# A change to a kernel

A Trainium2 kernel in raw Bass. Each change is traced through the code before it is run; then its result is given, and at the end why.

## The inputs

From the reference program:

~~~python
kernel_name = 'mk_prb_d1_jaxref_r8_3fcf5b'
~~~

The reference program's inputs, by name, type and shape:

~~~text
L0_attn_x: float32 [2, 512, 512]
L0_attn_Wq: float32 [4096, 512]
L0_attn_Wk: float32 [1024, 512]
L0_attn_Wv: float32 [1024, 512]
L0_attn_Wo: float32 [512, 4096]
L0_ffn_router_w: float32 [512, 16]
L0_ffn_router_b: float32 [16]
L0_ffn_router_bias: float32 [16]
L0_ffn_ew1: float32 [16, 512, 128]
L0_ffn_eb1: float32 [16, 128]
L0_ffn_ew2: float32 [16, 512, 128]
L0_ffn_eb2: float32 [16, 128]
L0_ffn_ew3: float32 [16, 128, 512]
L0_ffn_eb3: float32 [16, 512]
L0_ffn_sw1: float32 [512, 256]
L0_ffn_sb1: float32 [256]
L0_ffn_sw2: float32 [512, 256]
L0_ffn_sb2: float32 [256]
L0_ffn_sw3: float32 [256, 512]
L0_ffn_sb3: float32 [512]
~~~

## The kernel

This version passes the check below. Parts that the changes do not touch are left out, as marked.

~~~python
from contextlib import ExitStack
import numpy as np
import concourse.bass as bass
from concourse import mybir
F32 = mybir.dt.float32
F32R = mybir.dt.float32r
BF16 = mybir.dt.bfloat16
ALU = mybir.AluOpType
ACT = mybir.ActivationFunctionType
AX_X = mybir.AxisListType.X
P = 128
B, T, D = 2, 512, 512
TB = T // P
NB = B * TB
HC = D // P
HEADS, KV = 32, 8
G = HEADS // KV
E, GROUPS, TOPG, TOPK = 16, 4, 2, 2
EG = E // GROUPS
SLOTS = E + 2
PAIRS = SLOTS // 2
EPS = 1e-5
BIG = 3.0e38
MASKED = -1.0e38
TR_BANKS, ROUTE_BANK, GATE_BANKS = (5, 6), 7, (4, 5)
LT_BANKS = (3, 4)
UP_BANKS, LIN_BANKS, DOWN_BANKS = (0, 1), (2, 3), (4, 5, 6, 7)
B3_BANKS = UP_BANKS + LIN_BANKS
S_BANKS, PROJ_BANK, OUT_BANK, PT_BANKS, OT_BANK = (0, 1, 2), 3, 4, (5, 6), 7
FIRST_Q_BANKS, FIRST_KV_BANKS, FIRST_KT_BANK = (3, 0, 1, 2), (4, 5), 6
SHARE = [((0, 1), (2, 3)), ((0, 1), (2, 3)), ((0,), (1,), (2,), (3,)), ((0,), (1,), (2,), (3,))]
HALVES = [((0,), (1,)), ((0,), (1,)), ((0, 1), (2, 3)), ((0, 1), (2, 3))]
USES = 12
USE0 = [0, 2, 4, 8]
TRS = 10
TR0 = [0, 1, 3, 6]
Q_SLOT, Q_ORDER = (4, 0, 1, 3), (1, 2, 4, 6)
K_SLOT, K_ORDER, V_SLOT, V_ORDER = 2, 3, 4, 5
def wait_count(eng, sem, value):
    if not isinstance(value, int) or value > 0:
        eng.wait_ge(sem, value)
def count(per_step, g, b, k):
    return (2 * per_step) * g + (per_step * b + k)
def block_before(g, b, i, n=1):
    i -= n
    return (g, b, i) if i >= 0 else (g, 0, i + TB) if b else (g - 1, 1, i + TB)
def build(nc, x, wq, wk, wv, wo, experts, eb3, router_w, router_b, router_bias,
          q_cos, q_sin, k_rot, out):
    gate_rows = nc.dram_tensor("gate_rows", (E, B * T), F32).ap()
    xt = x.rearrange("(n p) d -> n p d", p=P)
    ot = out.rearrange("(n p) d -> n p d", p=P)
    with ExitStack() as ctx:
        def sb(name, shape, dt=F32, stack=ctx):
            return stack.enter_context(nc.sbuf_tensor(name, shape, dt))
        def sem(name):
            return ctx.enter_context(nc.semaphore(name))
# ... lines 57 to 62 left out
        bank = [ctx.enter_context(nc.psum_tensor(f"bank{i}", [P, 512], F32)) for i in range(8)]
        raw = sb("raw", [P, 5, D])
# ... lines 65 to 86 left out
        before = sb("before", [P, E, E], stack=early)
# ... lines 88 to 102 left out
        qc = sb("qc", [P, T])
        qs = sb("qs", [P, T])
        kr = sb("kr", [P, TB, 3, 64])
        wo_hi = sb("wo_hi", [P, G, D], F32R)
        wo_lo = sb("wo_lo", [P, G, D], F32R)
# ... lines 108 to 113 left out
        rot = sb("rot", [P, 3, T])
# ... lines 115 to 142 left out
        raw_in = [sem(f"raw_in{s}") for s in range(5)]
        w_hi_ok, w_split, wo_hi_ok, wo_split = sem("w_hi_ok"), sem("w_split"), sem("wo_hi_ok"), sem("wo_split")
# ... lines 145 to 149 left out
        oT_hi_ok, oT_split, o_psum, o_added = (sem(n) for n in ("oT_hi_ok", "oT_split", "o_psum", "o_added"))
# ... lines 151 to 153 left out
        EXPERTS_DONE = NB
        @block.sync
        def _(sp):
            def load(slot, src):
                sp.dma_start(raw[:, slot, :], src).then_inc(raw_in[slot], 16)
            for n in range(NB):
                sp.dma_start(y[:, n, :], xt[n]).then_inc(x_in[n], 16)
# ... lines 161 to 184 left out
            sp.wait_ge(b3_added, EXPERTS_DONE)
            sp.dma_start(qc[:, :], q_cos).then_inc(tables_in, 16)
            sp.dma_start(qs[:, :], q_sin).then_inc(tables_in, 16)
            sp.dma_start(kr[:, :, :, :], k_rot).then_inc(tables_in, 16)
            def key_head(g, more):
                def row(t, n):
                    return t[bass.ds(n, 1), :, :].rearrange("a p n -> (a p) n")
                for c, order in enumerate((Q_ORDER[1], Q_ORDER[2], K_ORDER, Q_ORDER[3])):
                    sp.wait_ge(w_split, 6 * g + order)
                    load(c, row(wo, G * g + c))
                if more:
                    sp.wait_ge(w_split, 6 * g + V_ORDER)
                    load(Q_SLOT[0], row(wq, G * g + G))
                    sp.wait_ge(wo_split, 4 * g + 1)
                    load(Q_SLOT[1], row(wq, G * g + (G + 1)))
                    sp.wait_ge(wo_split, 4 * g + 3)
                    load(Q_SLOT[2], row(wq, G * g + (G + 2)))
                    load(K_SLOT, row(wk, g + 1))
                    sp.wait_ge(wo_split, 4 * g + 4)
                    load(Q_SLOT[3], row(wq, G * g + (G + 3)))
                    sp.wait_ge(w_split, 6 * g + (6 + Q_ORDER[0]))
                    load(V_SLOT, row(wv, g + 1))
# ... lines 207 to 214 left out
        def _(pool):
# ... lines 216 to 228 left out
            def split(hi, lo, src, hi_ok, lo_ok, n):
                nc.gpsimd.tensor_scalar(hi, src, 1.0, 1.0, ALU.mult, ALU.mult).then_inc(hi_ok, 1)
                pool.wait_ge(hi_ok, n)
                nc.gpsimd.tensor_tensor(lo, src, hi.bitcast(F32), ALU.subtract).then_inc(lo_ok, 1)
            def expert_weights(q):
                for s in range(2):
# ... lines 235 to 251 left out
            def add_q(g, b, h):
                pool.wait_ge(q_turned, count(4, g, b, h + 1))
                wait_count(pool, q_split, count(4, g, b, h))
                nc.gpsimd.tensor_tensor(rot[:, 2, :], rot[:, 0, :], rot[:, 1, :], ALU.add).then_inc(q_summed, 1)
            def add_k(g, b, i):
                pool.wait_ge(k_turned, count(2, g, b, i + 1))
                nc.gpsimd.tensor_tensor(ksum[:, 2 * i:2 * i + 2, :], krot[:, 0], krot[:, 1], ALU.add)\
                    .then_inc(k_summed, 1)
            def split_q(g, h, used):
                wait_count(pool, q_psum, used)
                pool.wait_ge(raw_in[Q_SLOT[h]], 32 * g + 16)
                pool.sem_inc(pool_free, 1)
                split(wq_hi[:, h, :], wq_lo[:, h, :], raw[:, Q_SLOT[h], :], w_hi_ok, w_split, 6 * g + Q_ORDER[h])
            def split_kv(g, kv, used):
                slot, order = ((K_SLOT, K_ORDER), (V_SLOT, V_ORDER))[kv]
                wait_count(pool, kv_psum, used)
                pool.wait_ge(raw_in[slot], 32 * g + (16, 32)[kv])
                pool.sem_inc(pool_free, 1)
                src = raw[:, slot, :].rearrange("p (c o) -> p c o", c=HC)
                split(wkv_hi[:, :, kv, :], wkv_lo[:, :, kv, :], src, w_hi_ok, w_split, 6 * g + order)
            def normalise(g, b, i):
                pool.wait_ge(rsum_ok, count(4, g, b, i + 1))
                pool.sem_inc(pool_free, 1)
                for h in range(G):
                    row = prob[:, i % 2, h, 0:P * (i + 1)]
                    last = nc.gpsimd.tensor_scalar(row, row, rsum[:, G * i + h:G * i + h + 1], 1.0, ALU.mult, ALU.mult)
                last.then_inc(prob_ok, 1)
# ... lines 279 to 318 left out
        def _(act):
            act.wait_ge(var_ready, 1)
            nc.scalar.activation(lnt[:, 1, :], lnt[:, 0, :], ACT.Sqrt).then_inc(std_ready, 1)
            for n in range(B * HC):
                c, b = n % HC, n // HC
                act.wait_ge(xT_psum, n + 1)
                nc.scalar.activation(xT_hi[:, c, b * T:(b + 1) * T], bank[TR_BANKS[n % 2]][:, :], ACT.Copy)\
                    .then_inc(xT_hi_ok, 1)
            act.wait_ge(lT_psum, 1)
            for j in range(B):
                last = nc.scalar.activation(lT[:, j * T:(j + 1) * T], bank[LT_BANKS[j]][0:E, :], ACT.Copy)
            last.then_inc(lT_copied, 1)
            act.wait_ge(shifted_ok, 1)
            nc.scalar.activation(score, score, ACT.Exp).then_inc(exp_ok, 1)
            def gates_in_rows():
                act.wait_ge(gT_psum, 1)
                for j in range(2):
                    last = nc.scalar.activation(gT[:, j * T:(j + 1) * T], bank[GATE_BANKS[j]][:, :], ACT.Copy)
                last.then_inc(gT_copied, 1)
            def pair(q):
                for t in range(4):
                    s, b = t % 2, t // 2
                    act.wait_ge(up_psum, 4 * q + (t + 1))
                    wait_count(act, h_ok, 4 * q + (t - 1))
                    nc.scalar.activation(act_out[:, t % 2, :], bank[UP_BANKS[t % 2]][:, :], ACT.Silu,
                                         bias=ebias[:, s, 0:1]).then_inc(silu_ok, 1)
                    act.wait_ge(h_ok, 4 * q + (t + 1))
                    nc.scalar.activation(h_hi[:, s, b, :], hid[:, t % 2, :], ACT.Copy).then_inc(h_hi_ok, 1)
            pair(0)
            gates_in_rows()
            with act.Fori(1, PAIRS) as q:
                pair(q)
            act.wait_ge(b3_added, EXPERTS_DONE)
            def hi_q(g, b, h):
                act.wait_ge(q_summed, count(4, g, b, h + 1))
                nc.scalar.activation(q_hi[:, b, h, :], rot[:, 2, :], ACT.Copy).then_inc(q_hi_ok, 1)
            def hi_v(g, b, i, at=PROJ_BANK):
                act.wait_ge(k_turned, count(2, g, b, i + 1))
                if i == 0:
                    wait_count(act, pv_done, count(TRS, g, b, TR0[TB - 1] + 2 - 2 * TRS))
                src = bank[at].rearrange("p (n k o) -> p n k o", n=2, k=2)[:, :, 1, :]
                nc.scalar.activation(v_hi[:, b, 2 * i:2 * i + 2, :], src, ACT.Copy).then_inc(v_hi_ok, 1)
            def hi_kT(g, b, at=PROJ_BANK):
                act.wait_ge(kT_psum, count(1, g, b, 1))
                nc.scalar.activation(kT_hi[:, b, :], bank[at][:, :], ACT.Copy).then_inc(kT_hi_ok, 1)
            def exps(g, b, i, m):
                use = USE0[i] + m
                act.wait_ge(max_ok, count(USES, g, b, use + 1))
                for k, h in enumerate(SHARE[i][m]):
                    col = slice(G * i + h, G * i + h + 1)
                    last = nc.scalar.activation(prob[:, i % 2, h, 0:P * (i + 1)],
                                                bank[S_BANKS[use % 3]][:, 256 * k:256 * k + P * (i + 1)], ACT.Exp,
                                                bias=nmax[:, col], accum_out=psum_row[:, col])
                last.then_inc(exps_ok, 1)
            def hi_oT(pg, pb, pi):
                act.wait_ge(pv_done, count(TRS, pg, pb, TR0[pi] + pi + 1))
                wait_count(act, o_psum, count(4, pg, pb, pi - 1))
                nc.scalar.activation(oT_hi[:, pi % 2], bank[OT_BANK].rearrange("p (h t) -> p h t", h=G), ACT.Copy)\
                    .then_inc(oT_hi_ok, 1)
            def hi_pT(g, b, n):
                act.wait_ge(pT_psum, count(TRS, g, b, n + 1))
                wait_count(act, pv_done, count(TRS, g, b, n - 1))
                nc.scalar.activation(pT_hi[:, n % 2, :], bank[PT_BANKS[n % 2]][:, :], ACT.Copy).then_inc(pT_hi_ok, 1)
            hi_v(0, 0, 0, FIRST_KV_BANKS[0])
            hi_q(0, 0, 0)
            hi_v(0, 0, 1, FIRST_KV_BANKS[1])
            hi_q(0, 0, 1)
            hi_kT(0, 0, FIRST_KT_BANK)
            hi_q(0, 0, 2)
            hi_q(0, 0, 3)
            def slot(g, b, i, more, begun):
                following = (g, 1) if b == 0 else (g + 1, 0)
                feeds = more or b == 0
                last = block_before(g, b, i)
                values = [last[:2] + (TR0[last[2]] + j,) for j in range(last[2] + 1)] if begun else []
                if i == 0 and begun:
                    hi_q(g, b, TB - 1)
                for part in HALVES[i][0]:
                    exps(g, b, i, part)
                for v in values[:2]:
                    hi_pT(*v)
                for part in HALVES[i][1]:
                    exps(g, b, i, part)
                if feeds and i:
                    hi_q(*following, i - 1)
                for v in values[2:]:
                    hi_pT(*v)
                if feeds and i < 2:
                    hi_v(*following, i)
                if feeds and i == 2:
                    hi_kT(*following)
                if begun:
                    hi_oT(*last)
                if b == 0 and i == 1:
                    wait_count(act, o_psum, 8 * g)
                    for c in range(G):
                        act.wait_ge(raw_in[c], 32 * g + 32)
                        nc.scalar.activation(wo_hi[:, c, :], raw[:, c, :], ACT.Copy).then_inc(wo_hi_ok, 1)
            def key_head(g, more, first=False):
                for n in range(B * TB):
                    slot(g, n // TB, n % TB, more, n > 0 or not first)
            key_head(0, True, first=True)
            with act.Fori(1, KV - 1) as g:
                key_head(g, True)
            key_head(KV - 1, False)
            for j in range(TB):
                hi_pT(KV - 1, 1, TR0[TB - 1] + j)
            hi_oT(KV - 1, 1, TB - 1)
        @block.vector
        def _(dve):
            done = [0]
            def link(ins):
                done[0] += 1
                ins.then_inc(chain, 1)
                dve.wait_ge(chain, done[0])
# ... lines 434 to 443 left out
            var, std, inv, tmp = (lnt[:, k, :] for k in range(4))
            nc.vector.tensor_scalar(var, mv[:, :, 1], EPS, None, ALU.add).then_inc(var_ready, 1)
            dve.wait_ge(std_ready, 1)
            link(nc.vector.reciprocal(inv, std))
            link(nc.vector.tensor_tensor(tmp, inv, inv, ALU.mult))
            link(nc.vector.tensor_tensor(tmp, tmp, var, ALU.mult))
            link(nc.vector.tensor_scalar(tmp, tmp, -0.5, 1.5, ALU.mult, ALU.add))
            link(nc.vector.tensor_tensor(inv, inv, tmp, ALU.mult))
            for n in range(NB):
                nc.vector.tensor_scalar(xn[:, n, :], y[:, n, :], mv[:, n, 0:1], inv[:, n:n + 1],
                                        ALU.subtract, ALU.mult).then_inc(xn_ready, 1)
            dve.wait_ge(small_in, 64)
            link(nc.vector.tensor_copy(rw_hi[:, :, :], rw[:, :, :]))
            nc.vector.tensor_tensor(rw_lo[:, :, :], rw[:, :, :], rw_hi[:, :, :].bitcast(F32), ALU.subtract)\
                .then_inc(rw_ok, 1)
            link(nc.vector.tensor_copy(b3_hi[:, :], b3[:, :]))
            link(nc.vector.tensor_tensor(b3_lo[:, :], b3[:, :], b3_hi[:, :].bitcast(F32), ALU.subtract))
            for n in range(B * HC):
# ... lines 462 to 464 left out
                nc.vector.tensor_tensor(xT_lo[:, c, span], bank[TR_BANKS[n % 2]][:, :], xT_hi[:, c, span].bitcast(F32),
                                        ALU.subtract).then_inc(xT_ok, 1)
            def hidden(q, t):
                s, b = t % 2, t // 2
# ... lines 469 to 475 left out
                nc.vector.scalar_tensor_tensor(h, bank[LIN_BANKS[t % 2]][:, :], ebias[:, s, 1:2],
                                               gate[:, s, b * T:(b + 1) * T], ALU.add, ALU.mult).then_inc(lin_ok, 1)
                dve.wait_ge(lin_ok, 4 * q + (t + 1))
                dve.wait_ge(silu_ok, 4 * q + (t + 1))
                nc.vector.tensor_tensor(h, h, act_out[:, t % 2, :], ALU.mult).then_inc(h_ok, 1)
                dve.wait_ge(h_hi_ok, 4 * q + (t + 1))
                nc.vector.tensor_tensor(h_lo[:, s, b, :], h, h_hi[:, s, b, :].bitcast(F32), ALU.subtract)\
                    .then_inc(h_split, 1)
            def over_blocks(row):
                return row.unsqueeze(1).broadcast_to([P, NB, E])
            def over_experts(col):
                return col.unsqueeze(2).broadcast_to([P, NB, E])
# ... lines 488 to 490 left out
            link(nc.vector.tensor_reduce(red[:, 0, :], score, AX_X, ALU.max))
            nc.vector.tensor_tensor(score, score, over_experts(red[:, 0, :]), ALU.subtract).then_inc(shifted_ok, 1)
            dve.wait_ge(exp_ok, 1)
            link(nc.vector.tensor_reduce(red[:, 1, :], score, AX_X, ALU.add))
            link(nc.vector.reciprocal(red[:, 2, :], red[:, 1, :]))
            link(nc.vector.tensor_tensor(score, score, over_experts(red[:, 2, :]), ALU.mult))
            link(nc.vector.tensor_tensor(score, score, over_blocks(rb[:, 1, :]), ALU.add))
            def top(result, v, n, k, between=lambda t: None):
                v_i = v.unsqueeze(3).broadcast_to([P, NB, n, n])
                v_j = v.unsqueeze(2).broadcast_to([P, NB, n, n])
                more, same = beat[:, 0, :, 0:n, 0:n], beat[:, 1, :, 0:n, 0:n]
                link(nc.vector.tensor_tensor(more, v_j, v_i, ALU.is_gt))
                link(nc.vector.tensor_tensor(same, v_j, v_i, ALU.is_equal))
                between(1)
                link(nc.vector.tensor_tensor(same, same, before[:, 0:n, 0:n].unsqueeze(1).broadcast_to([P, NB, n, n]),
                                             ALU.mult))
                link(nc.vector.tensor_tensor(more, more, same, ALU.add))
                between(2)
                link(nc.vector.tensor_reduce(result, more, AX_X, ALU.add))
                link(nc.vector.tensor_scalar(result, result, float(k), None, ALU.is_lt))
            dve.wait_ge(consts, 8)
            in_groups = score.rearrange("p n (g e) -> p n g e", g=GROUPS)
            link(nc.vector.tensor_reduce(grp[:, 0], in_groups, AX_X, ALU.max))
            top(grp[:, 1], grp[:, 0], GROUPS, TOPG)
            link(nc.vector.tensor_scalar(grp[:, 2], grp[:, 1], -1.0, BIG, ALU.add, ALU.mult))
            masked_groups = masked.rearrange("p n (g e) -> p n g e", g=GROUPS)
            link(nc.vector.tensor_tensor(masked_groups, in_groups,
                                         grp[:, 1].unsqueeze(3).broadcast_to([P, NB, GROUPS, EG]), ALU.mult))
            link(nc.vector.tensor_tensor(masked_groups, masked_groups,
                                         grp[:, 2].unsqueeze(3).broadcast_to([P, NB, GROUPS, EG]), ALU.add))
            hidden(0, 0)
            top(chosen, masked, E, TOPK, between=lambda t: hidden(0, t))
            nc.vector.tensor_tensor(gates[:, :, 0:E], score, chosen, ALU.mult).then_inc(gates_ok, 1)
            def add_down(q, b):
                for k in range(TB):
                    n = TB * b + k
                    dve.wait_ge(down_psum, 8 * q + (n + 1))
                    nc.vector.tensor_tensor(y[:, n, :], y[:, n, :], bank[DOWN_BANKS[n % 4]][:, :], ALU.add)\
                        .then_inc(down_added, 1)
            hidden(0, 3)
            add_down(0, 0)
            with dve.Fori(1, PAIRS) as q:
                hidden(q, 0)
                hidden(q, 1)
                add_down(q - 1, 1)
                hidden(q, 2)
                hidden(q, 3)
                add_down(q, 0)
            link(nc.vector.tensor_copy(gT_hi[:, :], gT[:, :]))
            nc.vector.tensor_tensor(gT_lo[:, :], gT[:, :], gT_hi[:, :].bitcast(F32), ALU.subtract).then_inc(gT_ok, 1)
            add_down(PAIRS - 1, 1)
            for n in range(NB):
                dve.wait_ge(b3_psum, n + 1)
                nc.vector.tensor_tensor(y[:, n, :], y[:, n, :], bank[B3_BANKS[n % 4]][:, :], ALU.add)\
                    .then_inc(b3_added, 1)
            dve.wait_ge(tables_in, 48)
            def turn_q(g, b, h, at=PROJ_BANK, between=lambda: None):
                q = bank[at]
                dve.wait_ge(q_psum, count(4, g, b, h + 1))
                wait_count(dve, q_summed, count(4, g, b, h))
                nc.vector.tensor_tensor(rot[:, 0, :], q[:, :], qc[:, :], ALU.mult)
                between()
                nc.vector.tensor_tensor(rot[0:64, 1, :], q[64:128, :], qs[64:128, :], ALU.mult)
                nc.vector.tensor_tensor(rot[64:128, 1, :], q[0:64, :], qs[0:64, :], ALU.mult).then_inc(q_turned, 1)
            def lo_q(g, b, h):
                dve.wait_ge(q_hi_ok, count(4, g, b, h + 1))
                nc.vector.tensor_tensor(q_lo[:, b, h, :], rot[:, 2, :], q_hi[:, b, h, :].bitcast(F32), ALU.subtract)\
                    .then_inc(q_split, 1)
            def turn_k(g, b, i, at=PROJ_BANK):
                k = bank[at].rearrange("p (n k f o) -> p n k f o", n=2, k=2, f=2)[:, :, 0]
                table = kr[:, 2 * i:2 * i + 2]
                one, two = (krot[:, m].rearrange("p n (f o) -> p n f o", f=2) for m in range(2))
                dve.wait_ge(kv_psum, count(2, g, b, i + 1))
                wait_count(dve, k_summed, count(2, g, b, i))
                nc.vector.tensor_tensor(one, k, table[:, :, 0:1, :].broadcast_to([P, 2, 2, 64]), ALU.mult)
                nc.vector.tensor_tensor(two[:, :, 0, :], k[:, :, 1, :], table[:, :, 1, :], ALU.mult)
                nc.vector.tensor_tensor(two[:, :, 1, :], k[:, :, 0, :], table[:, :, 2, :], ALU.mult)\
                    .then_inc(k_turned, 1)
            def lo_v(g, b, i, at=PROJ_BANK):
                src = bank[at].rearrange("p (n k o) -> p n k o", n=2, k=2)[:, :, 1, :]
                dve.wait_ge(v_hi_ok, count(2, g, b, i + 1))
                nc.vector.tensor_tensor(v_lo[:, b, 2 * i:2 * i + 2, :], src, v_hi[:, b, 2 * i:2 * i + 2, :].bitcast(F32),
                                        ALU.subtract).then_inc(v_split, 1)
            def lo_kT(g, b, at=PROJ_BANK):
                dve.wait_ge(kT_hi_ok, count(1, g, b, 1))
                nc.vector.tensor_tensor(kT_lo[:, b, :], bank[at][:, :], kT_hi[:, b, :].bitcast(F32),
                                        ALU.subtract).then_inc(kT_split, 1)
            def maxima(g, b, i, m):
                heads = SHARE[i][m]
                use, k = USE0[i] + m, len(heads)
                s = bank[S_BANKS[use % 3]][:, :].rearrange("p (k s) -> p k s", k=k)[:, :, 0:P * (i + 1)]
                dve.wait_ge(s_psum, count(USES, g, b, use + 1))
                col = G * i + heads[0]
                nc.vector.tensor_reduce(nmax[:, col:col + k], s, AX_X, ALU.max, negate=True).then_inc(max_ok, 1)
            def inverse_sums(g, b, i):
                dve.wait_ge(exps_ok, count(USES, g, b, USE0[i] + len(SHARE[i])))
                nc.vector.reciprocal(rsum[:, G * i:G * i + G], psum_row[:, G * i:G * i + G]).then_inc(rsum_ok, 1)
            def lo_oT(pg, pb, pi):
                dve.wait_ge(oT_hi_ok, count(4, pg, pb, pi + 1))
                nc.vector.tensor_tensor(oT_lo[:, pi % 2], bank[OT_BANK].rearrange("p (h t) -> p h t", h=G),
                                        oT_hi[:, pi % 2].bitcast(F32), ALU.subtract).then_inc(oT_split, 1)
            def add_out(pg, pb, pi):
                dve.wait_ge(o_psum, count(4, pg, pb, pi + 1))
                n = TB * pb + pi
                nc.vector.tensor_tensor(y[:, n, :], y[:, n, :], bank[OUT_BANK][:, :], ALU.add).then_inc(o_added, 1)
            def lo_pT(g, b, n):
                dve.wait_ge(pT_hi_ok, count(TRS, g, b, n + 1))
                nc.vector.tensor_tensor(pT_lo[:, n % 2, :], bank[PT_BANKS[n % 2]][:, :],
                                        pT_hi[:, n % 2, :].bitcast(F32), ALU.subtract).then_inc(pT_split, 1)
            turn_k(0, 0, 0, FIRST_KV_BANKS[0])
            turn_q(0, 0, 0, FIRST_Q_BANKS[0])
            lo_v(0, 0, 0, FIRST_KV_BANKS[0])
            turn_k(0, 0, 1, FIRST_KV_BANKS[1])
            lo_q(0, 0, 0)
            turn_q(0, 0, 1, FIRST_Q_BANKS[1])
            lo_v(0, 0, 1, FIRST_KV_BANKS[1])
            lo_q(0, 0, 1)
            turn_q(0, 0, 2, FIRST_Q_BANKS[2])
            lo_kT(0, 0, FIRST_KT_BANK)
            lo_q(0, 0, 2)
            turn_q(0, 0, 3, FIRST_Q_BANKS[3])
            lo_q(0, 0, 3)
            def slot(g, b, i, more, begun, begun2):
                following = (g, 1) if b == 0 else (g + 1, 0)
                feeds = more or b == 0
                last = block_before(g, b, i)
                values = [last[:2] + (TR0[last[2]] + j,) for j in range(last[2] + 1)] if begun else []
                ahead = list(HALVES[i][0])
                if feeds and i:
                    if i == 1:
                        turn_q(*following, i - 1)
                    else:
                        turn_q(*following, i - 1, between=lambda: maxima(g, b, i, ahead.pop(0)))
                if i == 0 and begun:
                    lo_q(g, b, TB - 1)
                for part in ahead:
                    maxima(g, b, i, part)
                for v in values[:2]:
                    lo_pT(*v)
                for part in HALVES[i][1]:
                    maxima(g, b, i, part)
                if feeds and i:
                    lo_q(*following, i - 1)
                for v in values[2:3]:
                    lo_pT(*v)
                if feeds and i < 2:
                    turn_k(*following, i)
                for v in values[3:]:
                    lo_pT(*v)
                inverse_sums(g, b, i)
                if feeds and i < 2:
                    lo_v(*following, i)
                if feeds and i == 2:
                    lo_kT(*following)
                if begun:
                    lo_oT(*last)
                if feeds and i == 3:
                    turn_q(*following, i)
                if begun2:
                    add_out(*block_before(g, b, i, 2))
                if b == 0 and i == 1:
                    for c in range(G):
                        dve.wait_ge(wo_hi_ok, 4 * g + (c + 1))
                        nc.vector.tensor_tensor(wo_lo[:, c, :], raw[:, c, :], wo_hi[:, c, :].bitcast(F32),
                                                ALU.subtract).then_inc(wo_split, 1)
            def key_head(g, more, first=False):
                for n in range(B * TB):
                    slot(g, n // TB, n % TB, more, n > 0 or not first, n > 1 or not first)
            key_head(0, True, first=True)
            with dve.Fori(1, KV - 1) as g:
                key_head(g, True)
            key_head(KV - 1, False)
            for j in range(TB):
                lo_pT(KV - 1, 1, TR0[TB - 1] + j)
            add_out(KV - 1, 1, TB - 2)
            lo_oT(KV - 1, 1, TB - 1)
            add_out(KV - 1, 1, TB - 1)
        @block.tensor
        def _(pe):
            def product(dst, terms, stop=True):
                for k, (a_hi, a_lo, c_hi, c_lo) in enumerate(terms):
                    nc.tensor.matmul(dst, a_lo, c_hi, start=k == 0, stop=False)
                    nc.tensor.matmul(dst, a_hi, c_lo, start=False, stop=False)
                    last = nc.tensor.matmul(dst, a_hi, c_hi, start=False, stop=stop and k == len(terms) - 1)
                return last
            pe.wait_ge(consts, 8)
# ... lines 677 to 692 left out
            def logits_by_token():
                pe.wait_ge(lT_copied, 1)
                for n in range(NB):
                    last = nc.tensor.transpose(bank[ROUTE_BANK][:, n * E:(n + 1) * E], lT[:, n * P:(n + 1) * P],
                                               ident[0:E, 0:E])
                last.then_inc(logits_ok, 1)
            def gates_in_rows():
                pe.wait_ge(gates_ok, 1)
                for n in range(NB):
                    last = nc.tensor.transpose(bank[GATE_BANKS[n // TB]][:, n % TB * P:(n % TB + 1) * P],
                                               gates[:, n, :], ident[:, :])
                last.then_inc(gT_psum, 1)
            def output_biases():
                pe.wait_ge(gT_ok, 1)
                pe.wait_ge(silu_ok, 4 * PAIRS)
                pe.wait_ge(lin_ok, 4 * PAIRS)
                for n in range(NB):
                    cols = slice(n * P, (n + 1) * P)
                    wait_count(pe, b3_added, n - 3)
                    product(bank[B3_BANKS[n % 4]][:, :],
                            [(gT_hi[:, cols], gT_lo[:, cols], b3_hi[:, :], b3_lo[:, :])]).then_inc(b3_psum, 1)
            def up(q, t):
                s, b = t % 2, t // 2
                span = slice(b * T, (b + 1) * T)
                if b == 0:
                    pe.wait_ge(ew_split, 6 * q + (2 + 2 * s))
                wait_count(pe, silu_ok, 4 * q + (t - 1))
                wait_count(pe, lin_ok, 4 * q + (t - 1))
                for m, banks in enumerate((UP_BANKS, LIN_BANKS)):
                    last = product(bank[banks[t % 2]][:, :],
                                   [(ew_hi[:, s, m, c * P:(c + 1) * P], ew_lo[:, s, m, c * P:(c + 1) * P],
                                     xT_hi[:, c, span], xT_lo[:, c, span]) for c in range(HC)])
                last.then_inc(up_psum, 1)
            def down(q, b):
                pe.wait_ge(h_split, 4 * q + (2 * b + 2))
                if b == 0:
                    pe.wait_ge(ew_split, 6 * q + 6)
                for k in range(TB):
                    n = TB * b + k
                    wait_count(pe, down_added, 8 * q + (n - 3))
                    cols = slice(k * P, (k + 1) * P)
                    product(bank[DOWN_BANKS[n % 4]][:, :],
                            [(h_hi[:, s, b, cols], h_lo[:, s, b, cols], ew_hi[:, s, 2, :], ew_lo[:, s, 2, :])
                             for s in range(2)]).then_inc(down_psum, 1)
# ... lines 737 to 753 left out
            output_biases()
            def project_q(g, b, h, c, weights, at=None):
                span = slice(b * T, (b + 1) * T)
                if c == 0 and weights:
# ... lines 758 to 769 left out
                if c == HC - 1:
                    last.then_inc(q_psum, 1)
            def project_kv(g, b, i, k, weights, at=None):
                if weights and k == 0:
                    pe.wait_ge(w_split, 6 * g + V_ORDER)
                if at is None and k == 0:
                    pe.wait_ge(q_turned, count(4, g, b, i))
                n = TB * b + 2 * i + k
                cols = slice(n * P, (n + 1) * P)
                last = product(bank[PROJ_BANK if at is None else at][:, k * 2 * P:(k + 1) * 2 * P],
                               [(xT_hi[:, c, cols], xT_lo[:, c, cols],
                                 wkv_hi[:, c].rearrange("p k o -> p (k o)"),
                                 wkv_lo[:, c].rearrange("p k o -> p (k o)")) for c in range(HC)])
                if k == 1:
                    last.then_inc(kv_psum, 1)
            def transpose_k(g, b, at=None):
                if at is None:
                    pe.wait_ge(q_turned, count(4, g, b, 2))
                pe.wait_ge(k_summed, count(2, g, b, 2))
                for k in range(TB):
                    last = nc.tensor.transpose(bank[PROJ_BANK if at is None else at][:, k * P:(k + 1) * P], ksum[:, k, :], ident[:, :])
                last.then_inc(kT_psum, 1)
            def scores(g, b, i, half):
                if i == 0:
                    pe.wait_ge(kT_split, count(1, g, b, 1))
                    pe.wait_ge(q_split, count(4, g, b, (2, 4)[half]))
                width = max(256, P * (i + 1))
                cols = slice(i * P, (i + 1) * P)
                for m in HALVES[i][half]:
                    use = USE0[i] + m
                    wait_count(pe, exps_ok, count(USES, g, b, use - 2))
                    for k, h in enumerate(SHARE[i][m]):
                        s = bank[S_BANKS[use % 3]]
                        product(s[:, 256 * k:256 * k + width],
                                [(q_hi[:, b, h, cols], q_lo[:, b, h, cols], kT_hi[:, b, 0:width], kT_lo[:, b, 0:width])],
                                stop=False)
                        diagonal = 256 * k + P * i
                        last = nc.tensor.matmul(s[:, diagonal:diagonal + P], ident16[:, :], causal[:, :],
                                                start=False, stop=True)
                    last.then_inc(s_psum, 1)
            def transpose_p(g, b, i, j):
                n = TR0[i] + j
                if j == 0:
                    pe.wait_ge(prob_ok, count(4, g, b, i + 1))
                wait_count(pe, pT_split, count(TRS, g, b, n - 1))
                for h in range(G):
                    last = nc.tensor.transpose(bank[PT_BANKS[n % 2]][:, h * P:(h + 1) * P],
                                               prob[:, i % 2, h, j * P:(j + 1) * P], ident[:, :])
                last.then_inc(pT_psum, 1)
            def values(g, b, i, j):
                n = TR0[i] + j
                pe.wait_ge(pT_split, count(TRS, g, b, n + 1))
                if j == 0:
                    wait_count(pe, oT_split, count(4, g, b, i))
                a_hi, a_lo, c_hi, c_lo = v_hi[:, b, j, :], v_lo[:, b, j, :], pT_hi[:, n % 2, :], pT_lo[:, n % 2, :]
                nc.tensor.matmul(bank[OT_BANK][:, :], a_lo, c_hi, start=j == 0, stop=False)
                nc.tensor.matmul(bank[OT_BANK][:, :], a_hi, c_lo, start=False, stop=False)
                nc.tensor.matmul(bank[OT_BANK][:, :], a_hi, c_hi, start=False, stop=j == i).then_inc(pv_done, 1)
            def project_out(pg, pb, pi, h, wo_of=None):
                if h == 0:
                    if wo_of is not None:
                        pe.wait_ge(wo_split, 4 * wo_of + 4)
                    pe.wait_ge(oT_split, count(4, pg, pb, pi + 1))
                    wait_count(pe, o_added, count(4, pg, pb, pi))
                dst, k = bank[OUT_BANK][:, :], pi % 2
                nc.tensor.matmul(dst, oT_lo[:, k, h], wo_hi[:, h, :], start=h == 0, stop=False)
                nc.tensor.matmul(dst, oT_hi[:, k, h], wo_lo[:, h, :], start=False, stop=False)
                last = nc.tensor.matmul(dst, oT_hi[:, k, h], wo_hi[:, h, :], start=False, stop=h == G - 1)
                if h == G - 1:
                    last.then_inc(o_psum, 1)
            pe.wait_ge(b3_added, EXPERTS_DONE)
            project_kv(0, 0, 0, 0, True, FIRST_KV_BANKS[0])
            project_kv(0, 0, 0, 1, True, FIRST_KV_BANKS[0])
            for h in range(G):
                if h == 1:
                    project_kv(0, 0, 1, 0, True, FIRST_KV_BANKS[1])
                    project_kv(0, 0, 1, 1, True, FIRST_KV_BANKS[1])
                for c in range(HC):
                    project_q(0, 0, h, c, True, FIRST_Q_BANKS[h])
                if h == 2:
                    transpose_k(0, 0, FIRST_KT_BANK)
            def slot(g, b, i, more, begun, begun2):
                ng, nb = (g, 1) if b == 0 else (g + 1, 0)
                last, last2 = block_before(g, b, i), block_before(g, b, i, 2)
                steps_q, steps_kv, steps_out = [], [], []
                if more or b == 0:
                    steps_q = [lambda c=c: project_q(ng, nb, i, c, b == 1) for c in range(HC)]
                    if i < 2:
                        steps_kv = [lambda k=k: project_kv(ng, nb, i, k, b == 1) for k in range(2)]
                    elif i == 2:
                        steps_kv = [lambda: transpose_k(ng, nb)]
                if begun2:
                    wo_of = g if b == 0 and i == 2 else None
                    steps_out = [lambda h=h: project_out(*last2, h, wo_of) for h in range(G)]
                fill = steps_q + steps_out if i == TB - 1 else steps_kv + steps_out + steps_q
                scores(g, b, i, 0)
                n = last[2] + 1 if begun else 0
                for j in range(min(2, n)):
                    transpose_p(*last, j)
                scores(g, b, i, 1)
                for j in range(n):
                    if fill:
                        fill.pop(0)()
                    values(*last, j)
                    if j + 2 < n:
                        transpose_p(*last, j + 2)
                for work in fill:
                    work()
            def key_head(g, more, first=False):
                for n in range(B * TB):
                    slot(g, n // TB, n % TB, more, n > 0 or not first, n > 1 or not first)
            key_head(0, True, first=True)
            with pe.Fori(1, KV - 1) as g:
                key_head(g, True)
            key_head(KV - 1, False)
            last = (KV - 1, 1, TB - 1)
            transpose_p(*last, 0)
            transpose_p(*last, 1)
            for j in range(TB):
                project_out(KV - 1, 1, TB - 2, j)
                values(*last, j)
                if j + 2 < TB:
                    transpose_p(*last, j + 2)
            for h in range(G):
                project_out(*last, h)
def rotary_tables():
    half = P // 2
    inv = 1.0 / 500000.0 ** (np.arange(0, P, 2, dtype=np.float32) / P)
    wavelen = 2.0 * np.pi / inv
    scaled = np.where(wavelen > 1024.0, inv / 8.0, inv)
    smooth = (1024.0 / wavelen - 1.0) / (4.0 - 1.0)
    smoothed = (1.0 - smooth) / 8.0 * inv + smooth * inv
    medium = (wavelen <= 1024.0) & (wavelen >= 256.0)
    freq = np.where(medium, smoothed, scaled).astype(np.float32)
    angle = np.arange(T, dtype=np.float32)[:, None] * freq[None, :]
    cos, sin = np.cos(angle), np.sin(angle)
    scale = np.float32(1.0 / np.sqrt(P))
# ... lines 907 to 910 left out
def kernel(L0_attn_x, L0_attn_Wq, L0_attn_Wk, L0_attn_Wv, L0_attn_Wo, L0_ffn_router_w, L0_ffn_router_b,
# ... lines 912 to 915 left out
    def heads(w, n):
        return np.asarray(w).reshape(n, P, HC, P).transpose(0, 3, 2, 1).reshape(n, P, D)
    def halves(w):
        w = np.asarray(w)
        return np.moveaxis(w.reshape(*w.shape[:-1], 2, P), -2, 0)
    def rows(w1):
        return w1.reshape(SLOTS, HC, P, P).transpose(0, 2, 1, 3).reshape(SLOTS, P, D)
# ... lines 923 to 945 left out
    args = [nc.dram_tensor(k, a.shape, mybir.dt.from_np(a.dtype), kind="ExternalInput").ap()
            for k, a in arrays.items()]
    result = nc.dram_tensor("result", (B * T, D), F32, kind="ExternalOutput").ap()
# ... lines 949 to 952 left out
~~~

## The check

Each version is built for the chip and then run in the instruction-level simulator with its race detector on. The run must end, and the outputs must be finite and agree with the reference within bounds. A version can fail by a data race, a semaphore race, a deadlock, NaN or inf, wrong values, a read of memory that it has not written, or a refusal by the build. The simulator fills memory that was never written with NaN and refuses most reads of bytes that still belong to an earlier tile.

## Change 1, to the kernel above

~~~diff
--- before.py
+++ after.py
@@ -372,7 +372,7 @@
                 last.then_inc(exps_ok, 1)
             def hi_oT(pg, pb, pi):
                 act.wait_ge(pv_done, count(TRS, pg, pb, TR0[pi] + pi + 1))
-                wait_count(act, o_psum, count(4, pg, pb, pi - 1))
+                wait_count(act, o_psum, count(4 * G, pg, pb, G * (pi - 1)))
                 nc.scalar.activation(oT_hi[:, pi % 2], bank[OT_BANK].rearrange("p (h t) -> p h t", h=G), ACT.Copy)\
                     .then_inc(oT_hi_ok, 1)
             def hi_pT(g, b, n):
@@ -386,34 +386,55 @@
             hi_kT(0, 0, FIRST_KT_BANK)
             hi_q(0, 0, 2)
             hi_q(0, 0, 3)
+            def hi_wo(g, c):
+                wait_count(act, o_psum, 32 * g + (c + 1))
+                act.wait_ge(raw_in[c], 32 * g + 32)
+                nc.scalar.activation(wo_hi[:, c, :], raw[:, c, :], ACT.Copy).then_inc(wo_hi_ok, 1)
             def slot(g, b, i, more, begun):
                 following = (g, 1) if b == 0 else (g + 1, 0)
                 feeds = more or b == 0
                 last = block_before(g, b, i)
                 values = [last[:2] + (TR0[last[2]] + j,) for j in range(last[2] + 1)] if begun else []
-                if i == 0 and begun:
-                    hi_q(g, b, TB - 1)
-                for part in HALVES[i][0]:
-                    exps(g, b, i, part)
-                for v in values[:2]:
-                    hi_pT(*v)
-                for part in HALVES[i][1]:
-                    exps(g, b, i, part)
+                if i == 0:
+                    if begun:
+                        hi_q(g, b, TB - 1)
+                        hi_pT(*values[0])
+                    exps(g, b, 0, 0)
+                    if begun:
+                        hi_pT(*values[1])
+                    exps(g, b, 0, 1)
+                    for v in values[2:]:
+                        hi_pT(*v)
+                    if feeds:
+                        hi_v(*following, 0)
+                if i == 1:
+                    hi_pT(*values[0])
+                    exps(g, b, 1, 0)
+                    if b == 0:
+                        hi_wo(g, 0)
+                    exps(g, b, 1, 1)
+                    if b == 0:
+                        hi_wo(g, 1)
+                if i >= 2:
+                    exps(g, b, i, 0)
+                    hi_pT(*values[0])
+                    exps(g, b, i, 1)
+                    hi_pT(*values[1])
+                    exps(g, b, i, 2)
+                    exps(g, b, i, 3)
+                    for v in values[2:]:
+                        hi_pT(*v)
                 if feeds and i:
                     hi_q(*following, i - 1)
-                for v in values[2:]:
-                    hi_pT(*v)
-                if feeds and i < 2:
-                    hi_v(*following, i)
                 if feeds and i == 2:
                     hi_kT(*following)
                 if begun:
                     hi_oT(*last)
+                if feeds and i == 1:
+                    hi_v(*following, 1)
                 if b == 0 and i == 1:
-                    wait_count(act, o_psum, 8 * g)
-                    for c in range(G):
-                        act.wait_ge(raw_in[c], 32 * g + 32)
-                        nc.scalar.activation(wo_hi[:, c, :], raw[:, c, :], ACT.Copy).then_inc(wo_hi_ok, 1)
+                    hi_wo(g, 2)
+                    hi_wo(g, 3)
             def key_head(g, more, first=False):
                 for n in range(B * TB):
                     slot(g, n // TB, n % TB, more, n > 0 or not first)
@@ -544,12 +565,12 @@
                 nc.vector.tensor_tensor(y[:, n, :], y[:, n, :], bank[B3_BANKS[n % 4]][:, :], ALU.add)\
                     .then_inc(b3_added, 1)
             dve.wait_ge(tables_in, 48)
-            def turn_q(g, b, h, at=PROJ_BANK, between=lambda: None):
-                q = bank[at]
+            def turn_q1(g, b, h, at=PROJ_BANK):
                 dve.wait_ge(q_psum, count(4, g, b, h + 1))
                 wait_count(dve, q_summed, count(4, g, b, h))
-                nc.vector.tensor_tensor(rot[:, 0, :], q[:, :], qc[:, :], ALU.mult)
-                between()
+                nc.vector.tensor_tensor(rot[:, 0, :], bank[at][:, :], qc[:, :], ALU.mult)
+            def turn_q2(g, b, h, at=PROJ_BANK):
+                q = bank[at]
                 nc.vector.tensor_tensor(rot[0:64, 1, :], q[64:128, :], qs[64:128, :], ALU.mult)
                 nc.vector.tensor_tensor(rot[64:128, 1, :], q[0:64, :], qs[0:64, :], ALU.mult).then_inc(q_turned, 1)
             def lo_q(g, b, h):
@@ -590,7 +611,7 @@
                 nc.vector.tensor_tensor(oT_lo[:, pi % 2], bank[OT_BANK].rearrange("p (h t) -> p h t", h=G),
                                         oT_hi[:, pi % 2].bitcast(F32), ALU.subtract).then_inc(oT_split, 1)
             def add_out(pg, pb, pi):
-                dve.wait_ge(o_psum, count(4, pg, pb, pi + 1))
+                dve.wait_ge(o_psum, count(4 * G, pg, pb, G * (pi + 1)))
                 n = TB * pb + pi
                 nc.vector.tensor_tensor(y[:, n, :], y[:, n, :], bank[OUT_BANK][:, :], ALU.add).then_inc(o_added, 1)
             def lo_pT(g, b, n):
@@ -598,61 +619,89 @@
                 nc.vector.tensor_tensor(pT_lo[:, n % 2, :], bank[PT_BANKS[n % 2]][:, :],
                                         pT_hi[:, n % 2, :].bitcast(F32), ALU.subtract).then_inc(pT_split, 1)
             turn_k(0, 0, 0, FIRST_KV_BANKS[0])
-            turn_q(0, 0, 0, FIRST_Q_BANKS[0])
+            turn_q1(0, 0, 0, FIRST_Q_BANKS[0])
+            turn_q2(0, 0, 0, FIRST_Q_BANKS[0])
             lo_v(0, 0, 0, FIRST_KV_BANKS[0])
             turn_k(0, 0, 1, FIRST_KV_BANKS[1])
             lo_q(0, 0, 0)
-            turn_q(0, 0, 1, FIRST_Q_BANKS[1])
+            turn_q1(0, 0, 1, FIRST_Q_BANKS[1])
+            turn_q2(0, 0, 1, FIRST_Q_BANKS[1])
             lo_v(0, 0, 1, FIRST_KV_BANKS[1])
             lo_q(0, 0, 1)
-            turn_q(0, 0, 2, FIRST_Q_BANKS[2])
+            turn_q1(0, 0, 2, FIRST_Q_BANKS[2])
+            turn_q2(0, 0, 2, FIRST_Q_BANKS[2])
             lo_kT(0, 0, FIRST_KT_BANK)
             lo_q(0, 0, 2)
-            turn_q(0, 0, 3, FIRST_Q_BANKS[3])
+            turn_q1(0, 0, 3, FIRST_Q_BANKS[3])
+            turn_q2(0, 0, 3, FIRST_Q_BANKS[3])
             lo_q(0, 0, 3)
+            def lo_wo(g, c):
+                dve.wait_ge(wo_hi_ok, 4 * g + (c + 1))
+                nc.vector.tensor_tensor(wo_lo[:, c, :], raw[:, c, :], wo_hi[:, c, :].bitcast(F32),
+                                        ALU.subtract).then_inc(wo_split, 1)
             def slot(g, b, i, more, begun, begun2):
                 following = (g, 1) if b == 0 else (g + 1, 0)
                 feeds = more or b == 0
                 last = block_before(g, b, i)
                 values = [last[:2] + (TR0[last[2]] + j,) for j in range(last[2] + 1)] if begun else []
-                ahead = list(HALVES[i][0])
-                if feeds and i:
-                    if i == 1:
-                        turn_q(*following, i - 1)
-                    else:
-                        turn_q(*following, i - 1, between=lambda: maxima(g, b, i, ahead.pop(0)))
-                if i == 0 and begun:
-                    lo_q(g, b, TB - 1)
-                for part in ahead:
-                    maxima(g, b, i, part)
-                for v in values[:2]:
-                    lo_pT(*v)
-                for part in HALVES[i][1]:
-                    maxima(g, b, i, part)
-                if feeds and i:
-                    lo_q(*following, i - 1)
-                for v in values[2:3]:
-                    lo_pT(*v)
-                if feeds and i < 2:
-                    turn_k(*following, i)
-                for v in values[3:]:
-                    lo_pT(*v)
-                inverse_sums(g, b, i)
-                if feeds and i < 2:
-                    lo_v(*following, i)
+                maxima(g, b, i, 0)
+                if i == 0:
+                    if begun:
+                        lo_q(g, b, TB - 1)
+                    for v in values[:2]:
+                        lo_pT(*v)
+                    maxima(g, b, 0, 1)
+                    for v in values[2:3]:
+                        lo_pT(*v)
+                    inverse_sums(g, b, 0)
+                    for v in values[3:]:
+                        lo_pT(*v)
+                    if feeds:
+                        turn_k(*following, 0)
+                        lo_v(*following, 0)
+                if i == 1:
+                    if feeds:
+                        turn_q1(*following, 0)
+                    lo_pT(*values[0])
+                    if feeds:
+                        turn_q2(*following, 0)
+                    maxima(g, b, 1, 1)
+                    if b == 0:
+                        lo_wo(g, 0)
+                        lo_wo(g, 1)
+                    inverse_sums(g, b, 1)
+                    if feeds:
+                        lo_q(*following, 0)
+                if i >= 2:
+                    if feeds:
+                        turn_q1(*following, i - 1)
+                    maxima(g, b, i, 1)
+                    for v in values[:2]:
+                        lo_pT(*v)
+                    if feeds:
+                        turn_q2(*following, i - 1)
+                    maxima(g, b, i, 2)
+                    maxima(g, b, i, 3)
+                    for v in values[2:]:
+                        lo_pT(*v)
+                    inverse_sums(g, b, i)
+                    if feeds:
+                        lo_q(*following, i - 1)
                 if feeds and i == 2:
                     lo_kT(*following)
                 if begun:
                     lo_oT(*last)
+                if feeds and i == 1:
+                    turn_k(*following, 1)
+                    lo_v(*following, 1)
+                if b == 0 and i == 1:
+                    lo_wo(g, 2)
+                    lo_wo(g, 3)
                 if feeds and i == 3:
-                    turn_q(*following, i)
+                    turn_q1(*following, 3)
+                    turn_q2(*following, 3)
                 if begun2:
                     add_out(*block_before(g, b, i, 2))
-                if b == 0 and i == 1:
-                    for c in range(G):
-                        dve.wait_ge(wo_hi_ok, 4 * g + (c + 1))
-                        nc.vector.tensor_tensor(wo_lo[:, c, :], raw[:, c, :], wo_hi[:, c, :].bitcast(F32),
-                                                ALU.subtract).then_inc(wo_split, 1)
             def key_head(g, more, first=False):
                 for n in range(B * TB):
                     slot(g, n // TB, n % TB, more, n > 0 or not first, n > 1 or not first)
@@ -826,17 +875,16 @@
                 nc.tensor.matmul(bank[OT_BANK][:, :], a_hi, c_lo, start=False, stop=False)
                 nc.tensor.matmul(bank[OT_BANK][:, :], a_hi, c_hi, start=False, stop=j == i).then_inc(pv_done, 1)
             def project_out(pg, pb, pi, h, wo_of=None):
+                if wo_of is not None:
+                    pe.wait_ge(wo_split, 4 * wo_of + (h + 1))
                 if h == 0:
-                    if wo_of is not None:
-                        pe.wait_ge(wo_split, 4 * wo_of + 4)
                     pe.wait_ge(oT_split, count(4, pg, pb, pi + 1))
                     wait_count(pe, o_added, count(4, pg, pb, pi))
                 dst, k = bank[OUT_BANK][:, :], pi % 2
                 nc.tensor.matmul(dst, oT_lo[:, k, h], wo_hi[:, h, :], start=h == 0, stop=False)
                 nc.tensor.matmul(dst, oT_hi[:, k, h], wo_lo[:, h, :], start=False, stop=False)
                 last = nc.tensor.matmul(dst, oT_hi[:, k, h], wo_hi[:, h, :], start=False, stop=h == G - 1)
-                if h == G - 1:
-                    last.then_inc(o_psum, 1)
+                last.then_inc(o_psum, 1)
             pe.wait_ge(b3_added, EXPERTS_DONE)
             project_kv(0, 0, 0, 0, True, FIRST_KV_BANKS[0])
             project_kv(0, 0, 0, 1, True, FIRST_KV_BANKS[0])
@@ -861,14 +909,21 @@
                 if begun2:
                     wo_of = g if b == 0 and i == 2 else None
                     steps_out = [lambda h=h: project_out(*last2, h, wo_of) for h in range(G)]
-                fill = steps_q + steps_out if i == TB - 1 else steps_kv + steps_out + steps_q
+                if i == TB - 1:
+                    fill = steps_out[:1] + steps_q + steps_out[1:]
+                else:
+                    fill = steps_out[:2] + steps_kv + steps_out[2:] + steps_q
+                n = last[2] + 1 if begun else 0
                 scores(g, b, i, 0)
-                n = last[2] + 1 if begun else 0
                 for j in range(min(2, n)):
                     transpose_p(*last, j)
+                if i == 0 and fill:
+                    fill.pop(0)()
                 scores(g, b, i, 1)
+                if i in (1, 2) and fill:
+                    fill.pop(0)()
                 for j in range(n):
-                    if fill:
+                    if fill and (i, j) not in ((0, 0), (2, 1)):
                         fill.pop(0)()
                     values(*last, j)
                     if j + 2 < n:
~~~

### Trace

1. Hunks, in order.
- `hi_oT`: `o_psum` threshold rescaled to `count(4 * G, pg, pb, G * (pi - 1))`.
- New `hi_wo(g, c)` on ScalarE: waits on `o_psum` and `raw_in[c]`, writes `wo_hi[:, c, :]`, counts `wo_hi_ok`.
- ScalarE `slot`: reorders `hi_q`, `hi_pT`, `exps`, `hi_v`, `hi_kT`, `hi_oT` per `i`; spreads `hi_wo` 0..3 over slot (g,0,1).
- VectorE: `turn_q` becomes `turn_q1` (`rot[:, 0]`) and `turn_q2` (`rot[:, 1]`, `q_turned`).
- `add_out`: threshold becomes `count(4 * G, pg, pb, G * (pi + 1))`.
- VectorE prologue: uses the two halves back to back.
- New `lo_wo(g, c)` on VectorE; VectorE `slot` reordered.
- `project_out` on TensorE: waits `wo_split` per head, increments `o_psum` for every head.
- TensorE `slot`: new `fill` order and two extra `fill.pop` points.

2. New scale of `o_psum`. `last.then_inc(o_psum, 1)` now fires for each of G = 4 heads, so a block adds 4, a (g,b) half adds 16 and a key head adds 32. `count(16, g, b, k)` is 32g + 16b + k. `add_out(0,0,0)` waits for 4, the whole of block 0; `add_out(0,1,3)` waits for 16 + 16 = 32. `hi_oT(0,0,2)` waits for 4, meaning block 0 has been consumed before `oT_hi[:, 0]` is rewritten. For g = 1, `hi_oT(1,0,0)` waits for 32 - 4 = 28, which is seven blocks, through (0,1,2), the earlier user of half 0. Both rescaled thresholds agree with the old ones multiplied by 4.

3. `hi_wo`, the third user of `o_psum`. Its lines are `wait_count(act, o_psum, 32 * g + (c + 1))`, `act.wait_ge(raw_in[c], 32 * g + 32)` and the copy into `wo_hi[:, c, :]`. The removed wait was `8 * g` in block units: every block of earlier key heads, and nothing at g = 0. In the new unit, the last reader of the old `wo_hi[:, c]` is block (g-1,1,3), head c. The seven blocks of g-1 before it, with everything earlier, give 32g - 4, and its heads 0..c bring the value to 32g - 4 + (c + 1). The code asks for 32g + (c + 1), four more. Question: which instruction supplies those four?

4. At g = 0, c = 0 the wait is for value 1. `wait_count` skips only values of 0 or less, so `act.wait_ge(o_psum, 1)` is issued. `o_psum` starts at zero, and the printed increment is in `project_out`. In the first key head `begun2` is `n > 1`, so the first `project_out` belongs to slot n = 2, that is (0,0,2): `last2 = block_before(0,0,2,2) = (0,0,0)`. There `wo_of = g if b == 0 and i == 2 else None` gives 0.

5. `project_out(0,0,0,0, wo_of=0)` begins with `pe.wait_ge(wo_split, 4 * wo_of + (h + 1))`, so it needs `wo_split` >= 1. `wo_split` is incremented in `lo_wo`, which first does `dve.wait_ge(wo_hi_ok, 4 * g + (c + 1))`, here 1. `wo_hi_ok` is incremented by the copy in `hi_wo(0,0)`, behind the wait for `o_psum` >= 1. The circle is ScalarE `hi_wo(0,0)` -> TensorE `project_out(0,0,0,0)` -> VectorE `lo_wo(0,0)` -> ScalarE `hi_wo(0,0)`.

6. Could another engine break the circle? SP's `sp.wait_ge(wo_split, 4 * g + 1)` only consumes that count. GpSimd's `split` calls in the printed code increment `w_split`, not `wo_split`. Lines of `project_q` and of the TensorE preamble are left out, but the former concern query projection, and the preamble precedes any attention output. No printed line gives `o_psum` an increment before slot 2.

7. Does the program get that far? In slot (0,0,0), TensorE issues `scores` half 0, then `fill.pop(0)()`, which is `project_kv(0,1,0,0)` with a wait for `q_turned` >= 4. The VectorE prologue's last turn is `turn_q2(0,0,3)`, so 4 arrives. `maxima` 0 and 1, `exps` 0 and 1, `inverse_sums`, `turn_k`, `hi_v` and `lo_v` follow in matching order. Bank 3 last held query head 0 of the prologue; count 4 covers its reads.

8. In slot (0,0,1), TensorE does `scores` half 0 (bank 2), `transpose_p(0,0,0,0)` after `prob_ok` >= 1, then half 1. ScalarE does `hi_pT(0,0,0)`, then `exps(0,0,1,0)`, then `hi_wo(0,0)`. Its queue is strict FIFO, and the wait sits in its stream, so `exps(0,0,1,1)` behind it never issues. VectorE does `maxima` 0, `turn_q1(0,1,0)`, `lo_pT`, `turn_q2`, `maxima` 1, then waits in `lo_wo(0,0)`. `inverse_sums(0,0,1)` is behind that wait.

9. TensorE can go on a little: `project_kv(0,1,1,0)` needs `q_turned` >= 5, which `turn_q2(0,1,0)` supplies. In slot 2, `scores` uses 4 and 5 need `exps_ok` 2 and 3; the third count comes from `exps(0,0,1,0)`. Then `transpose_p(0,0,1,0)` needs `prob_ok` >= 2, hence `normalise`, hence `rsum_ok` 2, hence the blocked `inverse_sums`. This corrects step 5 in one respect: TensorE stops even earlier than the `wo_split` wait. The stall holds either way.

10. Do the new halves of the query turn race first? `turn_q1` keeps both waits, `q_psum` and `q_summed`, before writing `rot[:, 0]`; `turn_q2` writes `rot[:, 1]` later on the same engine, so the same `q_summed` wait covers it. GpSimd's `add_q` waits for `q_turned`, raised by the final instruction of `turn_q2`. The interposed `lo_pT` and `maxima` touch other buffers. That question closes.

11. Other early accesses. `hi_pT` still waits `pT_psum` and `pv_done`. Operands keep their engines and memories: `hi_wo` and `lo_wo` read `raw` and write SBUF tensors declared already. No tensor is added, so no space question arises.

12. Weighing. The circle in steps 4 and 5 needs no unlucky schedule: at g = 0 the first output weight is copied only after a product that uses that very weight. Slots before it show no unordered access in printed lines. The forecast is that all compute engines stop in slots (0,0,1) and (0,0,2) and the run never ends.

Verdict before the run: it deadlocks (chance of passing: 2 in 100).

### Result

The version deadlocked.

~~~text
DeadlockException: Deadlock detected!
simulate(): machine quiescent with 45 timeline(s) still parked — deadlock:
  core 0 I-1805: parked on SemWait { wait: SyncWait { sync_type: semaphore, id: 154, ant_name: Some("wo_hi_ok"), wait_mode: sem_ge_imm, wait_value: Some(1), wait_reg: None }, receive_overhead_ns: 7 }
  core 0 I-3326: parked on SemWait { wait: SyncWait { sync_type: semaphore, id: 165, ant_name: Some("v_split"), wait_mode: sem_ge_imm, wait_value: Some(4), wait_reg: None }, receive_overhead_ns: 29 }
[cut]
~~~

## Trying a fix

Steps 3 to 5 found it: `wo_hi_ok` 1 is `lo_wo(0, 0)`, behind `hi_wo(0, 0)`; `v_split` 4 is likely TensorE in left-out lines of `project_q`. The listing is cut. The added threshold needs step 3's 32g - 4 + (c + 1); no other user shares the slip.

~~~diff
--- before.py
+++ after.py
@@ -388,5 +388,5 @@
             hi_q(0, 0, 3)
             def hi_wo(g, c):
-                wait_count(act, o_psum, 32 * g + (c + 1))
+                wait_count(act, o_psum, 32 * g + (c - 3))
                 act.wait_ge(raw_in[c], 32 * g + 32)
                 nc.scalar.activation(wo_hi[:, c, :], raw[:, c, :], ACT.Copy).then_inc(wo_hi_ok, 1)
~~~

At g = 0 all four thresholds are at most 0 and are skipped. Later, 32g - 3 to 32g come from the four heads of block (g-1,1,3), projected in slot (g,0,1) without needing the new weights. That orders each overwrite after its last reader. The remaining risk is the order in the left-out GpSimd lines and `project_q` waits against the reordered slots; the printed streams show no second circle. Chance of passing: 88 in 100.

The patched version passed the check.

The run confirms that thresholds of `32 * g + (c - 3)` let the run end with right values and no race reported; the patched version was not run on a chip. The patch cures the fault: the wait is skipped at g = 0 and afterwards still holds each copy until head c of block (g-1,1,3) has read the old weight. It gives up nothing of the change, and no other printed `o_psum` wait needs mending. The cause placed the `v_split` waiter in left-out `project_q` lines, a guess marked likely.

## Why change 1 failed

A wait must not depend on work that follows it in the chain it holds up; the rule is in the code. Before the change, ScalarE waited with `wait_count(act, o_psum, 8 * g)`: all blocks of earlier key heads and nothing at g = 0, so the first weights were copied without waiting for any product. The changed thresholds ask for heads 0..c of block (g,0,0), whose products wait for those same new weights, at every g.

The Trainium skill's hang-debugging page lists unsatisfiable semaphore waits as a cause of hangs, so a chip would hang too (not run).

The trace in hindsight. Steps 3 to 5 decided it: the four surplus increments, then the circle through `wo_split` and `wo_hi_ok`. The first result settles that the circle is met, and the patched version's pass bears out step 3's arithmetic.

Step 9 is likely false in where it lets TensorE stop, at `transpose_p(0,0,1,0)` in slot 2. The counts it names for slot 2 are right, but TensorE likely never reaches that slot: in slot (0,0,1) its `fill` goes on to `project_q(0, 1, 1, ...)`, and the parked wait for `v_split` >= 4 with only 3 given fits there.

Step 12's "slots (0,0,1) and (0,0,2)" is likely false for the same reason: TensorE likely stops in slot (0,0,1) as well. Both steps were traced without the left-out `project_q` lines.

To carry over. When a counter is rescaled from per block to per head, recompute each wait from the last read it protects or the result it needs, and check, at the first trip and at later ones, that the increments it counts do not depend on an instruction behind the wait.
